# A change to a kernel

A Trainium2 kernel in raw Bass. Each change is traced through the code before it is run; then its result is given, and at the end why.

## The inputs

From the reference program:

~~~python
kernel_name = 'mk_seq_preln_d1_jaxref_r8_92be91'
_drawn_inputs = setup_inputs
def setup_inputs(seed: int=0):
    np.random.seed(seed)
    _w = jnp.asarray
    def _L0_attn_setup():
        import jax, jax.numpy as jnp
        import numpy as np
        B, L, D = (2, 256, 256)
        H, HK = (32, 8)
        HD = D // H
        W = 128
        key = jax.random.key(seed)
        ks = jax.random.split(key, 5)
        s = 1.0 / np.sqrt(D).astype(np.float32)
        return {'x': jax.random.normal(ks[0], (B, L, D), jnp.float32), 'wq': jax.random.normal(ks[1], (D, D), jnp.float32) * s, 'wk': jax.random.normal(ks[2], (D, HK * HD), jnp.float32) * s, 'wv': jax.random.normal(ks[3], (D, HK * HD), jnp.float32) * s, 'wo': jax.random.normal(ks[4], (D, D), jnp.float32) * s}
    _L0_attn_in = _L0_attn_setup()
    def _L0_ffn_setup():
        import jax, jax.numpy as jnp
        import numpy as np
        E, TOPK, H, I, NSH = (8, 2, 256, 640, 2)
        B, S = (2, 128)
        key = jax.random.key(seed)
        ks = jax.random.split(key, 8)
        sc = 0.02
        return {'x': jax.random.normal(ks[0], (B, S, H), dtype=jnp.float32), 'w_router': jax.random.normal(ks[1], (E, H), dtype=jnp.float32), 'wg': jax.random.normal(ks[2], (E, I, H), dtype=jnp.float32) * sc, 'wu': jax.random.normal(ks[3], (E, I, H), dtype=jnp.float32) * sc, 'wd': jax.random.normal(ks[4], (E, H, I), dtype=jnp.float32) * sc, 'sg': jax.random.normal(ks[5], (NSH, I, H), dtype=jnp.float32) * sc, 'su': jax.random.normal(ks[6], (NSH, I, H), dtype=jnp.float32) * sc, 'sd': jax.random.normal(ks[7], (NSH, H, I), dtype=jnp.float32) * sc}
    _L0_ffn_in = _L0_ffn_setup()
    _d = {'L0_attn_x': _L0_attn_in['x'], 'L0_attn_wq': _L0_attn_in['wq'], 'L0_attn_wk': _L0_attn_in['wk'], 'L0_attn_wv': _L0_attn_in['wv'], 'L0_attn_wo': _L0_attn_in['wo'], 'L0_ffn_w_router': _L0_ffn_in['w_router'], 'L0_ffn_wg': _L0_ffn_in['wg'], 'L0_ffn_wu': _L0_ffn_in['wu'], 'L0_ffn_wd': _L0_ffn_in['wd'], 'L0_ffn_sg': _L0_ffn_in['sg'], 'L0_ffn_su': _L0_ffn_in['su'], 'L0_ffn_sd': _L0_ffn_in['sd']}
    _x0 = _d['L0_attn_x']
    _d['L0_attn_x'] = jax.random.normal(jax.random.fold_in(jax.random.key(seed), 1), (2, 1024, 256), dtype=_x0.dtype)
    del _x0
    return _d
def setup_inputs(seed=0):
    import zlib
    import numpy as np
    out = dict(_drawn_inputs(seed))
    spreads = {}
    factors = {'L0_ffn_w_router': 3.41, 'L0_ffn_wg': 2.991, 'L0_ffn_wu': 2.963, 'L0_ffn_wd': 2.961}
    for name, (base, spread) in spreads.items():
        noise = np.random.default_rng([zlib.crc32(name.encode()), seed]).standard_normal(out[name].shape)
        drawn = base * np.exp(spread * noise) if base else spread * noise
        out[name] = jnp.asarray(drawn.astype(out[name].dtype))
    for name, factor in factors.items():
        out[name] = (out[name] * factor).astype(out[name].dtype)
    return out
~~~

## The kernel

This version passes the check below. Parts that the changes do not touch are left out, as marked.

~~~python
from contextlib import ExitStack
import numpy as np
import concourse.bass as bass
from concourse import mybir
P = 128
B, L, D = 2, 1024, 256
T = B * L
NT = T // P
H, KV, HD = 32, 8, 8
REP = H // KV
BAND = 128
E, TOPK, I, NSH = 8, 2, 640, 2
KD = D // P
KI = I // P
NC = 4
CT = T // NC
# ... lines 17 to 27 left out
NTILE = TOPK * T // P + E
NSLOT = NTILE * P
# ... lines 30 to 39 left out
I32 = mybir.dt.int32
U32 = mybir.dt.uint32
ds = bass.ds
QC, KT = L // 512, L // P
# ... lines 44 to 69 left out
def build(nc, x, wq, wk, wv, wo, wr, wexp, wsh, out):
    q_scr = nc.dram_tensor("q_scr", [PARTS, NG, HD, REP * L], BF16).ap()
    k_scr = nc.dram_tensor("k_scr", [PARTS, NG * HD, L], BF16).ap()
# ... lines 73 to 75 left out
    xn_scr = nc.dram_tensor("xn_scr", [T + P, D], F32).ap()
    ctx = ExitStack()
    with ctx:
        def sb(name, shape, dt=F32):
            return ctx.enter_context(nc.sbuf_tensor(name, shape, dt))[tuple(slice(None) for _ in shape)]
        def sem(name):
            return ctx.enter_context(nc.semaphore(name))
        xres = sb("xres", [P, NT, D])
        ident = sb("ident", [P, P])
        stats = sb("stats", [P, TPC, 6])
        meanvar = sb("meanvar", [P, TPC, 2])
        rstd = sb("rstd", [P, TPC])
        wo_sb = sb("wo_sb", [P, KD, D])
        wr_sb = sb("wr_sb", [P, KD, E])
        logits = sb("logits", [P, NT, E])
        rt = sb("rt", [P, 10, NT, E])
        per_t = sb("per_t", [P, 8, NT])
        per_e = sb("per_e", [P, 6, E])
        token_less_T = sb("token_less_T", [P, NT])
        slot_w = sb("slot_w", [P, NTILE])
        slot_from = sb("slot_from", [P, NTILE], I32)
        slot_to = sb("slot_to", [P, NTILE], I32)
        slot_f = sb("slot_f", [P, NTILE])
        row_no = sb("row_no", [P, NTILE])
        column = sb("column", [P, P])
        now_from = sb("now_from", [P, 2], I32)
        now_to = sb("now_to", [P, 2], I32)
# ... lines 103 to 108 stand in the diff
        tile_starts = sb("tile_starts", [P, NTILE + 1])
        prio = sb("prio", [P, NT, E])
        selb = sb("selb", [P, NT, E], BF16)
        before = sb("before", [P, P], BF16)
        onesb = sb("onesb", [P, P], BF16)
        WEXP = BLOCKS * BW
        WSLOT = 2 * WEXP
        ARENA = 29952
        fence = sb("fence", [P, 2 * WSLOT + ARENA])
        start = nc.sbuf_base - 4 * (2 * WSLOT + ARENA)
        def at(name, shape, dt, word):
            return nc.alloc_sbuf_tensor_at(name, shape, dt, offset=start + 4 * word)[tuple(slice(None) for _ in shape)]
        wr_all = at("wr_all", [P, WSLOTS, BLOCKS, 2, BW], F32R, 0)
        arena = at("arena", [P, ARENA], F32, 2 * WSLOT)
        X2, HSH = 2 * WSLOT, 2 * WSLOT + 2 * KD * T
        HR = 3
        x2T = at("x2T", [P, 2, KD, T], F32R, 2 * WSLOT + X2)
        hsh = at("hsh", [P, HR, 2, CT], F32R, 2 * WSLOT + HSH)
        w_staged = wr_all[:, 1, 1:3]
# ... lines 128 to 147 left out
        tile_hot = [carve(2 * NT * NTILE).rearrange("p (t v j) -> p t v j", t=NT, v=2), None]
        from_tile = carve(NT * (NTILE + 1)).rearrange("p (t j) -> p t j", t=NT)
        cmp = carve(NTILE * E).rearrange("p (j e) -> p j e", e=E)
        assert top[0] <= ring_end
        top[0] = ring_end
        tile_hot[1] = carve(2 * NT * NTILE).rearrange("p (t v j) -> p t v j", t=NT, v=2)
# ... lines 154 to 185 left out
        flag = carve(1).bitcast(I32)
# ... lines 187 to 189 left out
        zero = carve(D)
# ... lines 191 to 202 left out
        w_in, const = sem("w_in"), sem("const")
        dve_step, pool_step = sem("dve_step"), sem("pool_step")
        a_xn, a_tp, a_xT, a_proj, a_v, a_vsb = (sem(n) for n in ("a_xn", "a_tp", "a_xT", "a_proj", "a_v", "a_vsb"))
        a_p0, a_rem, a_p1, a_p2 = (sem(n) for n in ("a_p0", "a_rem", "a_p1", "a_p2"))
        qk_stored = [sem("qk_stored0"), sem("qk_stored1")]
        shift_stored = sem("shift_stored")
        m_in, m_scores, m_free, m_t, m_shift = (sem(n) for n in ("m_in", "m_scores", "m_free", "m_t", "m_shift"))
        m_step = sem("m_step")
        st_in = [sem("st_in0"), sem("st_in1")]
        s_ready, s_free, masked, p_free, acc_free = (sem(n) for n in ("s_ready", "s_free", "masked", "p_free", "acc_free"))
        v_staged = sem("v_staged")
        o_stored = [sem("o_stored0"), sem("o_stored1")]
        c_in, c_oT, c_proj, c_xn, c_kept, c_tp = (sem(n) for n in ("c_in", "c_oT", "c_proj", "c_xn", "c_kept", "c_tp"))
        c_xT, c_xTc, c_lg, c_lsb = (sem(n) for n in ("c_xT", "c_xTc", "c_lg", "c_lsb"))
        r_exp, r_sel, r_rank, r_hot, r_table, r_tiles, r_index = (sem(n) for n in (
            "r_exp", "r_sel", "r_rank", "r_hot", "r_table", "r_tiles", "r_index"))
        w_raw, w_stored = [sem("w_raw0"), sem("w_raw1")], [sem("w_stored0"), sem("w_stored1")]
        w_hi, w_split, w_ready = sem("w_hi"), sem("w_split"), sem("w_ready")
        w_loaded = [sem(f"w_loaded{n}") for n in range(WSLOTS)]
        c_xlo, s_hi, s_split, e_xlo, e_hThi, r_pos, r_pos_hot, r_place = (sem(n) for n in (
            "c_xlo", "s_hi", "s_split", "e_xlo", "e_hThi", "r_pos", "r_pos_hot", "r_place"))
        s_gu, s_act, s_hid, s_down, s_out = (sem(n) for n in ("s_gu", "s_act", "s_hid", "s_down", "s_out"))
        e_in = [sem("e_in0"), sem("e_in1")]
# ... lines 226 to 232 stand in the diff
        x_in = [sem(f"x_in{c}") for c in range(NC)]
        a_sq, a_norm, u_norm, u_top, u_root, u_row, u_bias, u_flag = (sem(n) for n in (
            "a_sq", "a_norm", "u_norm", "u_top", "u_root", "u_row", "u_bias", "u_flag"))
# ... lines 236 to 242 stand in the diff
        QK_STORE = 16 * 3
        STACK_IN = 16 * 2 * PARTS
        PAIR_IN = STACK_IN + 16
        block = ctx.enter_context(nc.Block())
        def wait_apart(eng, what, value):
            eng.wait_ge(what, value)
            eng.sem_inc(apart, 1)
        def layernorm(eng, src, dst, base, n0, xn_done, round_):
            n = n0
            for t in range(TPC):
                nc.vector.bn_stats(stats[:, t, :], src(t)).then_inc(dve_step, 1)
                n += 1
            for t in range(TPC):
                wait_apart(eng, dve_step, base + n0 + t + 1)
                nc.vector.bn_aggr(meanvar[:, t, :], stats[:, t, :]).then_inc(dve_step, 1)
                n += 1
            eng.wait_ge(dve_step, base + n)
            nc.vector.tensor_scalar(rstd[:, :], meanvar[:, :, 1], EPS, None, ALU.add).then_inc(ln_var, 1)
            eng.wait_ge(ln_sd, round_)
            nc.vector.reciprocal(rstd[:, :], rstd[:, :]).then_inc(dve_step, 1)
            n += 1
            eng.wait_ge(dve_step, base + n)
            for t in range(TPC):
                last = nc.vector.tensor_scalar(dst(t), src(t), meanvar[:, t, 0:1], rstd[:, t:t + 1],
                                               ALU.subtract, ALU.mult)
# ... lines 268 to 272 left out
        LEAST_PAIRS = TOPK * T // P // 2
        def for_pairs(eng, ahead, body):
            pairs = eng.value_load(last_pairs[0:1, 0:1], min_val=LEAST_PAIRS - 2, max_val=NTILE // 2 - 2)
            with eng.Fori(0, LEAST_PAIRS - ahead) as i:
                body(i)
            with eng.Fori(LEAST_PAIRS - ahead, NTILE // 2 - ahead) as i:
                with eng.If(pairs > i + (ahead - 2)):
                    body(i)
            return pairs
        @block.sync
        def _(sp):
            for one in (*qk_stored, m_scores, shift_stored, *o_stored, c_proj, c_kept, m_shift, s_hid, s_out, e_xT,
                        e_hid, e_hT, e_y, e_xlo, e_mm, *w_stored, a_vsb, a_normax, c_lsb):
                sp.sem_inc(one, FIRST)
            sp.sem_inc(w_split, 2)
            for c in range(NC):
                sp.dma_start(xres[:, c * TPC:(c + 1) * TPC, :],
                             x[c * CT:(c + 1) * CT, :].rearrange("(t p) d -> p t d", p=P)).then_inc(x_in[c], 16)
            sp.wait_ge(zero_ready, 1)
            for n in range(2):
# ... lines 293 to 300 stand in the diff
                    sp.dma_start(q_dst[r * 24:(r + 1) * 24, :, :],
                                 q_scr[:, ds(n, 1)].rearrange("a o d x -> (o a) d x")).then_inc(sems, 16)
                    sp.dma_start(k_dst[r * 24:(r + 1) * 24, :],
                                 k_scr[r, ds(n * HD, HD), :].unsqueeze(0).to_broadcast([PARTS, HD, L])) \
                        .then_inc(sems, 16)
            for c in range(NC):
                b, qc = divmod(c, QC)
                for m in range(3):
                    sp.wait_ge(a_p2, c * 3 + m + 1)
                    r0, r = (b * (H * HD) + m * P, P) if m < 2 else (b * (KV * HD), KV * HD)
                    rows = (q_rows if m < 2 else k_scr)[:, r0:r0 + r, qc * CT:(qc + 1) * CT]
                    sp.dma_start(rows.rearrange("a r t -> r a t"), parts[0:r, qc, m, :, :]).then_inc(qk_stored[qc], 16)
                if c == QC:
                    for n in range(QC):
                        sp.wait_ge(qk_stored[n], QK_STORE + FIRST)
                    sp.wait_ge(const, N_CONST)
                    for n in range(2):
                        load_stack(n, qst[:, n], kst[:, n], st_in[n])
            for qc in range(QC):
                sp.wait_ge(qk_stored[qc], B * QK_STORE + FIRST)
            sp.wait_ge(shift_stored, 32 + FIRST)
            def load_shift(n, s):
                sp.dma_start(qst[ROWS:ROWS + SHIFT_ROWS, s, :, :],
                             shift_scr[ds(n, 1)].rearrange("o a (h t) q -> (o a) h (t q)", h=REP)).then_inc(st_in[s], 16)
            sp.wait_ge(u_flag, 1)
            with sp.If(sp.value_load(flag[0:1, 0:1], min_val=0, max_val=1) > 0):
                with sp.Fori(0, NG) as n:
# ... lines 328 to 330 left out
                    sp.dma_start(shift_scr[ds(n, 1)].rearrange("o a r q -> r (o a) q"), shift[0:REP * KT, :, :]) \
# ... lines 332 to 336 left out
            with sp.Else():
                for n in range(2):
                    sp.sem_inc(st_in[n], 16)
# ... lines 340 to 342 left out
            def store_acc(n, qc):
                sp.wait_ge(acc_free, n * QC + (2 + qc + 1))
                for h in range(REP):
                    sp.dma_start(o_scr[qc, ds(n, 1), h, :, :].rearrange("o r t -> (o r) t"),
                                 osb[32 * h:32 * h + 2 * HD, qc, :]).then_inc(o_stored[qc], 16)
            def load_raw(n, blocks, first):
                for p in range(2):
                    sp.wait_ge(w_split, n * 2 + (p + 1))
                    sp.dma_start(raw[:, p, :], blocks[ds(n * 2 + (p - first), 1)].rearrange("o p n -> (o p) n")) \
                        .then_inc(w_raw[p], 16)
            def store_split(n):
                for p in range(2):
                    sp.wait_ge(w_split, n * 2 + (p + 3))
                    sp.dma_start(w_scr[ds(n * 2 + p, 1)].rearrange("o p w n -> (o p) (w n)"),
# ... lines 357 to 391 left out
            sp.wait_ge(p_free, (NG + 1) * UNITS)
            for qc in range(QC):
                sp.wait_ge(o_stored[qc], 16 * REP * NG + FIRST)
            for p in range(2):
                sp.wait_ge(w_stored[p], 16 * SPLIT_PAIRS + FIRST)
            def load_expert(e):
                n = slot_of(e)
                for k in range(BLOCKS):
                    sp.dma_start(wr_all[:, n, k].rearrange("p w n -> p (w n)").bitcast(F32),
                                 w_scr[e * BLOCKS + k].rearrange("p w n -> p (w n)")).then_inc(w_loaded[n], 16)
                    sp.wait_ge(w_loaded[n], 16 * (e // WSLOTS * BLOCKS + k + 1))
                sp.sem_inc(w_ready, 1)
            load_expert(0)
            def store_rows(c):
                sp.wait_ge(s_out, c * TPC + TPC + FIRST)
                sp.dma_start(out[c * CT:(c + 1) * CT, :].rearrange("(t p) d -> p t d", p=P),
                             xres[:, c * TPC:(c + 1) * TPC, :]).then_inc(row_out[c], 16)
            for c in range(NC - 1):
                store_rows(c)
# ... lines 411 to 417 stand in the diff
            store_rows(NC - 1)
            for e in range(2, WSLOTS):
                load_expert(e)
            for e in range(WSLOTS, E):
                tiles = sp.value_load(tile_end[0:1, e - WSLOTS:e - WSLOTS + 1], min_val=0, max_val=NTILE)
# ... lines 423 to 429 stand in the diff
            def step(ins):
                n[0] += 1
                ins.then_inc(pool_step, 1)
                pool.wait_ge(pool_step, n[0])
            step(nc.gpsimd.memset(ident[:, :], 0.0))
# ... lines 435 to 440 stand in the diff
                                             base=0, pattern=[[-rows, 32]], channel_multiplier=1))
                nc.gpsimd.affine_select(out=headsum[:, w, :], in_=headsum[:, w, :], compare_op=ALU.is_ge, fill=0.0,
                                        base=rows - 1, pattern=[[rows, 32]], channel_multiplier=-1) \
                    .then_inc(first_const, 1)
            step(nc.gpsimd.memset(vaug[:, :, :, :], 0.0))
            nc.gpsimd.memset(vaug[:, :, :, HD:2 * HD], 1.0).then_inc(first_const, 1)
            nc.gpsimd.memset(qst[:, :, :, :].bitcast(F32), 0.0).then_inc(const, 1)
            nc.gpsimd.memset(kst[:, :, :], 1.0).then_inc(const, 1)
            nc.gpsimd.memset(ones_row[:, :], 1.0).then_inc(const, 1)
            step(nc.gpsimd.memset(before[:, :], 1.0))
            nc.gpsimd.affine_select(out=before[:, :], in_=before[:, :], compare_op=ALU.is_gt, fill=0.0, base=0,
                                    pattern=[[1, P]], channel_multiplier=-1).then_inc(const, 1)
# ... lines 453 to 458 stand in the diff
                           allow_small_or_imprecise_dtypes=True).then_inc(const, 1)
            nc.gpsimd.iota(token_less_T[:, :], [[P, NT]], base=-T, channel_multiplier=1,
# ... lines 461 to 466 stand in the diff
            step(nc.gpsimd.memset(bandmask[:, :], MASKED))
            step(nc.gpsimd.affine_select(out=bandmask[:, :], in_=bandmask[:, :], compare_op=ALU.is_gt, fill=0.0,
                                         base=(KT - 1) * P, pattern=[[-1, wide]], channel_multiplier=1))
            nc.gpsimd.affine_select(out=bandmask[:, :], in_=bandmask[:, :], compare_op=ALU.is_ge, fill=0.0,
                                    base=BAND - (KT - 1) * P, pattern=[[1, wide]], channel_multiplier=-1) \
                .then_inc(band_ready, 1)
            with pool.Fori(0, NG) as n_:
                for u in range(UNITS):
                    for qt, own in masked_tiles(u):
                        wait_apart(pool, s_free, n_ * NGR + (2 + last_group(u) + 1))
                        c0 = u * REP % RING
                        ap = prob[:, c0:c0 + REP, qt * P:(qt + 1) * P]
                        last = nc.gpsimd.affine_select(
                            out=ap, in_=ap, compare_op=ALU.is_ge if own else ALU.is_gt, fill=0.0, base=0,
                            pattern=[[0, REP], [-1 if own else 1, P]], channel_multiplier=1 if own else -1)
                        last.then_inc(masked, 1)
            def stage(dst, src, n):
                nc.gpsimd.tensor_copy(dst, src).then_inc(now_ix, 1)
                wait_apart(pool, now_ix, n)
            def gather(j, p, n):
                need = pool.value_load(tile_need[0:1, ds(j, 1)], min_val=1, max_val=E)
                wait_apart(pool, w_ready, need)
                stage(now_from[:, p:p + 1], slot_from[:, ds(j, 1)], n)
# ... lines 490 to 507 stand in the diff
            for p in range(2):
                pool.wait_ge(e_tx, p + 1)
                gather(p + 2, p, p + 3)
            for c in range(NC):
                pool.wait_ge(row_out[c], 16)
            def pair_rows(i):
                for p in range(2):
# ... lines 515 to 524 stand in the diff
            def root(n):
                act.wait_ge(ln_var, n)
                nc.scalar.activation(rstd[:, :], rstd[:, :], ACT.Sqrt).then_inc(ln_sd, 1)
            def xT1_out(c):
                act.wait_ge(a_tp, c + 1)
                for k in range(KD):
                    nc.scalar.copy(x1T[:, c % 2, k, :], ps[:, k, :]).then_inc(a_xT, 1)
            def first_parts(c):
                qc = c % QC
                act.wait_ge(qk_stored[qc], c // QC * QK_STORE + FIRST)
                for m in range(3):
                    r = P if m < 2 else KV * HD
                    act.wait_ge(a_proj, c * 3 + m + 1)
                    nc.scalar.copy(parts[0:r, qc, m, 0, :], ps[0:r, 2 + m, :]).then_inc(a_p0, 1)
                    act.wait_ge(a_p0, c * 3 + m + 1)
                    nc.scalar.activation(squares[0:r, qc, m, :], parts[0:r, qc, m, 0, :], ACT.Square).then_inc(a_sq, 1)
                    act.wait_ge(a_rem, c * 3 + m + 1)
                    nc.scalar.copy(parts[0:r, qc, m, 1, :], rem[0:r, qc, m, :]).then_inc(a_p1, 1)
            for dst, w in ((wq_sb, wq), (wk_sb, wk), (wv_sb, wv), (wo_sb, wo), (wr_sb, wr)):
# ... lines 544 to 556 left out
            act.sem_inc(p_free, UNITS)
            with act.Fori(0, NG) as n:
                for k, (c, m) in enumerate(GROUPS):
# ... lines 560 to 565 left out
            def x2_out(c):
                act.wait_ge(c_tp, c + 1)
                for k in range(KD):
                    nc.scalar.copy(x2T[:, 0, k, ds(c * CT, CT)], ps[:, 6 + k, :]).then_inc(c_xT, 1)
                act.dma_start(xn_scr[ds(c * CT, CT), :].rearrange("(t p) d -> p t d", p=P), xnc).then_inc(c_kept, 16)
# ... lines 571 to 587 left out
            nc.scalar.activation(rt[:, 0, :, :], logits[:, :, :], ACT.Exp, scale=-1.0).then_inc(r_exp, 1)
            shared(NC - 1, False)
            def xT_out(j, p):
                act.wait_ge(e_tx, j + 1)
                nc.scalar.copy(xsT[:, p, 0], ps[:, 7, 0:D].rearrange("p (k t) -> p k t", k=KD)).then_inc(e_xT, 1)
            def hT_out(j, p):
                act.wait_ge(e_th, j + 1)
                nc.scalar.copy(hidT[:, p, 0].rearrange("p k t -> p (k t)"),
                               ps[:, 4:6, :].rearrange("p b n -> p (b n)")[:, 0:I]).then_inc(e_hThi, 1)
            def gate(j, p):
                act.wait_ge(e_gu, j + 1)
                nc.scalar.activation(gact[:, p, :], ps[:, 0:3, :].rearrange("p b n -> p (b n)")[:, 0:I], ACT.Silu) \
                    .then_inc(e_act, 1)
            xT_out(0, 0)
            gate(0, 0)
            xT_out(1, 1)
            def pair(i):
                for p in range(2):
                    j = i * 2 + p
# ... lines 607 to 613 stand in the diff
            hT_out(j + 1, 1)
        @block.vector
        def _(dve):
# ... lines 617 to 623 stand in the diff
                layernorm(dve, lambda t: xres[:, c * TPC + t, :], lambda t: xn1[:, c % 2, t, :], c * A_LN, 0, a_xn, c + 1)
            def last_parts(c):
                b, qc = divmod(c, QC)
                for m in range(3):
                    r = P if m < 2 else KV * HD
                    dve.wait_ge(a_p0, c * 3 + m + 1)
                    nc.vector.tensor_tensor(rem[0:r, qc, m, :], ps[0:r, 2 + m, :], parts[0:r, qc, m, 0, :],
                                            ALU.subtract).then_inc(a_rem, 1)
                    dve.wait_ge(a_p1, c * 3 + (m + 1 + 3))
                    nc.vector.tensor_tensor(parts[0:r, qc, m, 2, :], rem[0:r, qc, m, :], parts[0:r, qc, m, 1, :],
                                            ALU.subtract).then_inc(a_p2, 1)
                dve.wait_ge(a_v, c + 1)
                nc.vector.tensor_copy(vaug[:, b * KV:(b + 1) * KV, qc * TPC:(qc + 1) * TPC, 0:HD],
                                      ps[:, 5, 0:TPC * KV * HD].rearrange("p (t g d) -> p g t d", t=TPC, g=KV)) \
                    .then_inc(a_vsb, 1)
                dve.wait_ge(a_norm, c + 1)
                nc.vector.reduce_max(norms[0:96, c:c + 1], ps[0:96, 6, :], AX).then_inc(a_normax, 1)
            norm1(0)
            norm1(1)
# ... lines 643 to 649 left out
            dve.wait_ge(const, N_CONST)
# ... lines 651 to 655 left out
            nc.vector.tensor_tensor(norm_row[0:1, 2:3], norm_row[0:1, 0:1], norm_row[0:1, 1:2], ALU.mult) \
                .then_inc(u_step, 1)
            dve.wait_ge(u_step, 2)
            nc.vector.tensor_scalar(norm_row[0:1, 2:3], norm_row[0:1, 2:3], SCALE * SCALE * ROUNDING, 1e30,
                                    ALU.mult, ALU.min).then_inc(u_top, 1)
# ... lines 661 to 663 left out
            nc.vector.tensor_scalar(flag[0:1, :], norm_row[0:1, 4:5], -1.0, 1.0, ALU.mult, ALU.add).then_inc(u_flag, 1)
            nc.vector.scalar_tensor_tensor(out=norm_row[0:1, 5:6], in0=norm_row[0:1, 3:4], scalar=-1.0,
                                           in1=norm_row[0:1, 4:5], op0=ALU.mult, op1=ALU.mult).then_inc(u_flag, 1)
            dve.wait_ge(u_shift, 1)
            nc.vector.tensor_copy(shift_by[:, :], ps[:, 7, 128:129]).then_inc(u_bias, 1)
            base = NC * A_DVE
            dve.wait_ge(u_flag, 2)
            with dve.If(dve.value_load(flag[0:1, 0:1], min_val=0, max_val=1) > 0):
                dve.wait_ge(band_ready, 1)
                with dve.Fori(0, NG) as g:
                    for q in range(REP * KT):
                        wait_apart(dve, m_scores, g * (REP * KT) + (q + 1) + FIRST)
                        w0 = (KT - 1 - q % KT) * P
                        nc.vector.tensor_tensor_reduce(
                            out=maxjunk[:, q % 2, :], in0=ps[:, 2 * (q % 2):2 * (q % 2) + 2, :].rearrange("p b n -> p (b n)"),
                            in1=bandmask[:, w0:w0 + L], scale=1.0, scalar=-3.0e38, op0=ALU.add, op1=ALU.max,
# ... lines 680 to 682 left out
                    nc.vector.tensor_scalar(shift[0:REP * KT, 0, :], ps[0:REP * KT, 7, 0:P], -1.0, None, ALU.mult) \
                        .then_inc(m_step, 1)
                    dve.wait_ge(m_step, g + 1)
                    nc.vector.scalar_tensor_tensor(out=shift[0:REP * KT, 1, :], in0=ps[0:REP * KT, 7, 0:P], scalar=-1.0,
                                                   in1=shift[0:REP * KT, 0, :], op0=ALU.mult, op1=ALU.subtract) \
                        .then_inc(m_shift, 1)
            def stage_values(g, s):
                nc.vector.tensor_copy(vst[:, s, :, :], vaug[:, ds(g, 1), :, :].rearrange("p o t c -> p (o t) c")) \
# ... lines 691 to 719 left out
            def x_rows(c, t):
                return xres[:, ds(c * TPC + t, 1), :].rearrange("p o d -> p (o d)")
            first_base = base
# ... lines 723 to 728 left out
            def normalize(c):
                dve.wait_ge(dve_step, c * C_DVE + (first_base + INVERT))
                nc.vector.tensor_tensor(numer, numer, denom, ALU.mult).then_inc(c_oT, 1)
            def new_rows(c):
                n = INVERT
                for t in range(TPC):
                    dve.wait_ge(c_proj, c * 2 + (t // 2 + 1 + FIRST))
                    nc.vector.tensor_tensor(x_rows(c, t), x_rows(c, t), ps[:, 6 + t // 2, t % 2 * D:(t % 2 + 1) * D],
                                            ALU.add).then_inc(dve_step, 1)
# ... lines 738 to 743 left out
            def xT_copy(c):
# ... lines 745 to 748 left out
                nc.vector.tensor_tensor(x2T[:, 1, :, ds(c * CT, CT)], xTc, x2T[:, 0, :, ds(c * CT, CT)].bitcast(F32),
                                        ALU.subtract).then_inc(c_xlo, 1)
            def logits_out(c):
                dve.wait_ge(c_lg, c + 1)
                nc.vector.tensor_scalar(logits[:, ds(c * TPC, TPC), :],
# ... lines 754 to 756 left out
            def shared(c, more, routing=()):
                if more:
                    invert(c + 1, 0)
                for q in range(STEPS):
                    dve.wait_ge(s_act, c * STEPS + (q + 1))
                    nc.vector.tensor_tensor(hsf[:, q % 2, :], gsh[:, q % 2, :], ps[:, 2 * (q % 2) + 1, :], ALU.mult) \
# ... lines 763 to 779 left out
                for t in range(TPC):
                    nc.vector.tensor_tensor(x_rows(c, t), x_rows(c, t), ps[:, 4 + t // 2, t % 2 * D:(t % 2 + 1) * D],
                                            ALU.add).then_inc(s_out, 1)
# ... lines 783 to 791 left out
            base += NC * C_DVE
            count = [base]
            def link(ins):
                count[0] += 1
                ins.then_inc(dve_step, 1)
                dve.wait_ge(dve_step, count[0])
# ... lines 798 to 801 left out
            def best(s, m, one):
                link(nc.vector.reduce_max(m, s, AX))
                link(nc.vector.tensor_tensor(eq, s, over(m), ALU.is_equal))
                link(nc.vector.tensor_tensor(eq, eq, prio[:, :, :], ALU.mult))
                link(nc.vector.reduce_max(top, eq, AX))
                link(nc.vector.tensor_tensor(one, eq, over(top), ALU.is_equal))
            def select_first():
                dve.wait_ge(r_exp, 1)
                link(nc.vector.tensor_scalar(score, rt[:, 0], 1.0, None, ALU.add))
                link(nc.vector.reciprocal(score, score))
                best(score, m1, first)
            def select_second():
                link(nc.vector.scalar_tensor_tensor(out=s2, in0=first, scalar=-4.0, in1=score, op0=ALU.mult, op1=ALU.add))
                best(s2, m2, second)
                link(nc.vector.tensor_tensor(sel, first, second, ALU.add))
                nc.vector.tensor_copy(selb[:, :, :], sel).then_inc(r_sel, 1)
            def weigh():
                link(nc.vector.tensor_tensor(wsum, m1, m2, ALU.add))
                link(nc.vector.reciprocal(wsum, wsum))
                link(nc.vector.tensor_tensor(w1, m1, wsum, ALU.mult))
                link(nc.vector.tensor_tensor(w2, m2, wsum, ALU.mult))
# ... lines 823 to 825 left out
            def count_rows():
# ... lines 827 to 830 left out
                for sh in (1, 2, 4, 8):
                    link(nc.vector.tensor_copy(scan[1 - a][:, 0:sh], scan[a][:, 0:sh]))
                    link(nc.vector.tensor_tensor(scan[1 - a][:, sh:NT], scan[a][:, sh:NT], scan[a][:, 0:NT - sh], ALU.add))
# ... lines 834 to 836 left out
            def count_tiles():
# ... lines 838 to 845 left out
                for sh in (1, 2, 4):
                    link(nc.vector.tensor_copy(pair[1 - a][:, 0:sh], pair[a][:, 0:sh]))
                    link(nc.vector.tensor_tensor(pair[1 - a][:, sh:E], pair[a][:, sh:E], pair[a][:, 0:E - sh], ALU.add))
                    a = 1 - a
                assert a == 1
                link(nc.vector.tensor_tensor(first_slot, ends, ntile, ALU.subtract))
                link(nc.vector.tensor_scalar(first_slot, first_slot, float(P), None, ALU.mult))
            def place():
                rank = ps[:, 6, 0:NT * E].rearrange("p (t e) -> p t e", t=NT)
                link(nc.vector.tensor_tensor(pre, pre, first_slot.unsqueeze(1).to_broadcast([P, NT, E]), ALU.add))
                nc.vector.tensor_tensor(pre, pre, rank, ALU.add).then_inc(r_place, 1)
                dve.wait_ge(r_place, 1)
                for slot, one in ((slot0, first), (slot1, second)):
                    link(nc.vector.tensor_tensor(eq, pre, one, ALU.mult))
                    link(nc.vector.reduce_sum(slot, eq, AX))
            def count_tiles_and_place():
                count_tiles()
                place()
            def tiles():
# ... lines 865 to 870 stand in the diff
                link(nc.vector.tensor_scalar(slot_f[:, :], steps[:, :], 2.0, ends[:, E - 1:E], ALU.mult, ALU.is_lt))
                link(nc.vector.reduce_sum(pair_f, slot_f[:, :], AX))
                nc.vector.tensor_scalar(last_pairs[:, :], pair_f, -2.0, None, ALU.add).then_inc(r_tiles, 1)
                link(nc.vector.tensor_scalar(slot_f[:, :], tile_ef[:, :], float(WSLOTS - 2), -float(WSLOTS), ALU.is_ge, ALU.mult))
                link(nc.vector.tensor_scalar(slot_w[:, :], tile_ef[:, :], float(2 * WSLOTS - 2), -float(WSLOTS), ALU.is_ge,
                                             ALU.mult))
# ... lines 877 to 883 stand in the diff
                link(nc.vector.tensor_tensor(from_tile, over_tiles(slot, NTILE + 1),
                                             tile_starts[:, :].unsqueeze(1).to_broadcast([P, NT, NTILE + 1]), ALU.is_ge))
                link(nc.vector.reduce_sum(tile_no, from_tile[:, :, 1:], AX))
                nc.vector.scalar_tensor_tensor(out=slot, in0=tile_no, scalar=-float(P), in1=slot, op0=ALU.mult, op1=ALU.add) \
                    .then_inc(r_pos, 1)
                link(nc.vector.tensor_tensor(hot[:, :, 1, :], from_tile[:, :, 0:NTILE], from_tile[:, :, 1:], ALU.subtract))
                link(nc.vector.tensor_tensor(hot[:, :, 0, :], hot[:, :, 1, :], over_tiles(token_less_T[:, :], NTILE), ALU.mult))
                nc.vector.tensor_tensor(hot[:, :, 1, :], hot[:, :, 1, :], over_tiles(w, NTILE), ALU.mult).then_inc(r_hot, 1)
            def place_rows(k):
                if k == 0:
                    dve.wait_ge(row_out[1], 16)
                    dve.wait_ge(row_out[2], 16)
                else:
                    dve.wait_ge(c_kept, 16 * NC + FIRST)
                dve.wait_ge(r_pos, k + 1)
                nc.vector.tensor_tensor(pos_hot[k], column[:, :].unsqueeze(1).to_broadcast([P, NT, P]),
                                        (slot0, slot1)[k].unsqueeze(2).to_broadcast([P, NT, P]), ALU.is_equal) \
                    .then_inc(r_pos_hot, 1)
            def slot_table():
                dve.wait_ge(r_table, TOPK)
                link(nc.vector.tensor_copy(slot_w[:, :], ps[:, 6, NTILE:2 * NTILE]))
                link(nc.vector.tensor_scalar(slot_f[:, :], ps[:, 6, 0:NTILE], 0.0, None, ALU.is_equal))
                link(nc.vector.tensor_tensor(slot_f[:, :], slot_f[:, :], row_no[:, :], ALU.mult))
                link(nc.vector.tensor_tensor(slot_f[:, :], slot_f[:, :], ps[:, 6, 0:NTILE], ALU.add))
                nc.vector.tensor_scalar(slot_to[:, :], slot_f[:, :], float(T), None, ALU.add).then_inc(r_index, 1)
                nc.vector.tensor_scalar(slot_from[:, :], ps[:, 6, 0:NTILE], float(T), None, ALU.add).then_inc(r_index, 1)
# ... lines 910 to 916 left out
            def up(j, p):
                dve.wait_ge(e_act, j + 1)
                nc.vector.tensor_tensor(hid[:, p, :], gact[:, p, :],
                                        ps[:, 0:3, :].rearrange("p b n -> p (b n)")[:, I:2 * I], ALU.mult) \
# ... lines 921 to 931 left out
            def y_out(j, p):
                dve.wait_ge(e_mm, j + 1 + FIRST)
                wait_apart(dve, y_free, j + 1)
                nc.vector.tensor_scalar(ysb[:, p, :], ps[:, 6, 0:D], slot_w[:, ds(j, 1)], None, ALU.mult).then_inc(e_y, 1)
# ... lines 936 to 952 left out
        def _(pe):
# ... lines 954 to 991 left out
            pe.wait_ge(const, N_CONST)
# ... lines 993 to 996 left out
            with pe.If(pe.value_load(flag[0:1, 0:1], min_val=0, max_val=1) > 0):
# ... lines 998 to 1083 left out
            def slot_products(k):
# ... lines 1085 to 1088 left out
                for t in range(NT):
                    last = nc.tensor.matmul(ps[:, 6, 0:2 * NTILE], pos_hot[k][:, t, :],
# ... lines 1091 to 1094 left out
            def shared_up(c, q):
                pe.wait_ge(s_hid, c * STEPS + max(q - 1, 0) + FIRST)
                for half in range(2):
                    o = half * I + (q % KI) * P
                    for k in range(KD):
                        for w, v in PRODUCTS:
                            last = nc.tensor.matmul(ps[:, 2 * (q % 2) + half, :], wr_all[:, q // KI, k, w, o:o + P],
                                                    x2T[:, v, k, ds(c * CT, CT)], start=(k == 0 and w + v == 0),
# ... lines 1103 to 1120 left out
                    shared_up(c, q)
                    if more and q == 4:
                        project(c + 1)
                    if not more and q == 2:
                        ranks()
                    if q >= 2:
                        shared_down(c, q - 2)
                    if not more and q in (7, 8):
                        slot_products(q - 7)
                    if more and q == 7:
                        transpose_rows(c + 1)
                    if more and q == 9:
                        router(c + 1)
                shared_down(c, STEPS - 2)
                shared_down(c, STEPS - 1)
            project(0)
            transpose_rows(0)
            router(0)
            pe.wait_ge(w_split, (E + NSH) * BLOCKS + 2)
# ... lines 1140 to 1146 stand in the diff
                for k in range(KD):
                    last = nc.tensor.transpose(ps[:, 7, k * P:(k + 1) * P], xsb[:, p, k * P:(k + 1) * P], ident[:, :])
                last.then_inc(e_tx, 1)
            PIECES = [(n0, min(512, 2 * I - n0)) for n0 in range(0, 2 * I, 512)]
            def slot_tile(j):
                return pe.value_load(tile_slot[0:1, ds(j, 1)], min_val=0, max_val=WSLOTS - 1)
            def routed_up_first(j, p, slot, later=True):
                pe.wait_ge(e_xlo, j + 1 + FIRST)
                if later:
                    pe.wait_ge(e_act, j)
                routed_up(p, slot, PIECES[0:1])
            def routed_up(p, slot, pieces):
                for n0, n in pieces:
                    for k in range(KD):
                        for w, v in PRODUCTS:
                            last = nc.tensor.matmul(ps[:, n0 // 512, 0:n], xsT[:, p, v, k, :],
                                                    wr_all[:, ds(slot, 1), k, w, n0:n0 + n].rearrange("p o n -> p (o n)"),
                                                    start=(k == 0 and w + v == 0),
                                                    stop=(k == KD - 1 and (w, v) == PRODUCTS[-1]))
# ... lines 1166 to 1173 left out
            def routed_down(j, p, slot):
                pe.wait_ge(e_hT, j + 1 + FIRST)
                pe.wait_ge(e_y, j + FIRST)
                for k in range(KI):
                    for w, v in PRODUCTS:
                        last = nc.tensor.matmul(ps[:, 6, 0:D], hidT[:, p, v, k, :],
                                                wr_all[:, ds(slot, 1), 2, w, k * D:(k + 1) * D].rearrange("p o n -> p (o n)"),
# ... lines 1181 to 1214 left out
def kernel(**inputs):
    import concourse.bacc as bacc
    from concourse.bass_utils import run_bass_kernel_spmd
    def expert_layout(gate, up, down):
# ... lines 1219 to 1221 left out
        gu = np.concatenate([g, u], axis=3).reshape(n, KD, P, BW)
        d = down.transpose(0, 2, 1).reshape(n, KI, P, D).transpose(0, 2, 1, 3).reshape(n, 1, P, BW)
        return np.concatenate([gu, d], axis=1).reshape(n * BLOCKS, P, BW)
    a = {k[3:]: np.asarray(v) for k, v in inputs.items()}
    arrays = {
        "x": a["attn_x"].reshape(T, D),
        "wq": a["attn_wq"].reshape(D, KV, REP, HD).transpose(0, 1, 3, 2).reshape(D, D),
         "wk": a["attn_wk"], "wv": a["attn_wv"], "wo": a["attn_wo"],
        "w_router": a["ffn_w_router"].T,
# ... lines 1231 to 1236 left out
    args.append(nc.dram_tensor("out", (T + P, D), F32, kind="ExternalOutput").ap())
    build(nc, *args)
    r = run_bass_kernel_spmd(nc, [arrays], core_ids=[0])
    return r.results[0]["out"][:T].reshape(_OUT[0])
~~~

## The check

Each version is built for the chip and then run in the instruction-level simulator with its race detector on. The run must end, and the outputs must be finite and agree with the reference within bounds. A version can fail by a data race, a semaphore race, a deadlock, NaN or inf, wrong values, a read of memory that it has not written, or a refusal by the build. The simulator fills memory that was never written with NaN and refuses most reads of bytes that still belong to an earlier tile. The race detector takes semaphore waits and drains, with what follows from them, as order. Queue order serves between TensorE's matmuls and transposes, except in the row-tile case below; on another engine it does not order a compute instruction's write after an earlier compute instruction's read, whatever the distance. It also counts as data races, when nothing orders them, two engines on one PSUM bank and 32-partition quadrant, reads included; two matmuls from different row tiles of one tiling mode into one bank and quadrant; and two Pool instructions in which different Q7 cores both read or both write the same 16 partitions, the cores being counted from each operand's start partition. A wait on an engine's compute instruction covers its earlier compute instructions. Most reads of SBUF or PSUM bytes last written under another tensor's name are refused, padding included.

## Change 1, to the kernel above

~~~diff
--- before.py
+++ after.py
@@ -103,6 +103,9 @@
         tile_ef = sb("tile_ef", [P, NTILE])
         tile_slot = sb("tile_slot", [P, NTILE], I32)
         tile_need = sb("tile_need", [P, NTILE], I32)
+        tile_after = sb("tile_after", [P, NTILE], I32)
+        tile_first = sb("tile_first", [P, NTILE])
+        adds_before = sb("adds_before", [P, NTILE])
         last_pairs = sb("last_pairs", [P, 1], I32)
         tile_end = sb("tile_end", [P, E], I32)
         steps = sb("steps", [P, NTILE])
@@ -226,7 +229,8 @@
         e_tx, e_xT, e_gu, e_act, e_hid, e_th, e_hT, e_mm, e_y = (sem(n) for n in (
             "e_tx", "e_xT", "e_gu", "e_act", "e_hid", "e_th", "e_hT", "e_mm", "e_y"))
         row_out = [sem(f"row_out{c}") for c in range(NC)]
-        e_added, y_free, now_ix, padded = sem("e_added"), sem("y_free"), sem("now_ix"), sem("padded")
+        e_added = [sem("e_added0"), sem("e_added1")]
+        y_free, now_ix = sem("y_free"), sem("now_ix")
         apart = sem("apart")
         ln_var, ln_sd = sem("ln_var"), sem("ln_sd")
         first_const, zero_ready, ident_ready = sem("first_const"), sem("zero_ready"), sem("ident_ready")
@@ -236,7 +240,7 @@
         u_shift, u_step, a_normax = sem("u_shift"), sem("u_step"), sem("a_normax")
         band_ready = sem("band_ready")
         N_FIRST = 4
-        N_CONST = 11
+        N_CONST = 13
         A_LN = 2 * TPC + 1 + TPC - 1
         A_DVE = A_LN
         C_DVE = 4 + TPC + 2 * TPC + 1 + TPC - 1
@@ -293,8 +297,6 @@
                 sp.dma_start(shift_scr[n * 8:(n + 1) * 8].rearrange("n a r q -> (n a r) q")
                              .rearrange("(p x) q -> p (x q)", p=P),
                              zero.bitcast(BF16)[:, 0:512]).then_inc(shift_stored, 16)
-            for rows in (xn_scr, out):
-                sp.dma_start(rows[T:T + P, :], zero).then_inc(padded, 16)
             q_rows = q_scr.rearrange("a n d (h l) -> a (n d h) l", l=L)
             def load_stack(n, q_dst, k_dst, sems):
                 for r in range(PARTS):
@@ -411,7 +413,7 @@
             sp.wait_ge(c_lsb, NC + FIRST)
             sp.wait_ge(c_kept, 16 * NC + FIRST)
             sp.wait_ge(r_table, TOPK)
-            sp.wait_ge(r_tiles, 4)
+            sp.wait_ge(r_tiles, 5)
             for p in range(2):
                 sp.wait_ge(e_in[p], 16)
             load_expert(1)
@@ -423,7 +425,8 @@
                 sp.wait_ge(e_mm, tiles + FIRST)
                 load_expert(e)
             pairs = sp.value_load(last_pairs[0:1, 0:1], min_val=LEAST_PAIRS - 2, max_val=NTILE // 2 - 2)
-            wait_apart(sp, e_added, pairs * 32 + 64)
+            for p in range(2):
+                wait_apart(sp, e_added[p], pairs * 16 + 48)
         @block.gpsimd
         def _(pool):
             n = [0]
@@ -435,6 +438,9 @@
             nc.gpsimd.affine_select(out=ident[:, :], in_=ident[:, :], compare_op=ALU.not_equal, fill=1.0, base=0,
                                     pattern=[[-1, P]], channel_multiplier=1).then_inc(ident_ready, 1)
             nc.gpsimd.memset(zero[:, :], 0.0).then_inc(zero_ready, 1)
+            pool.wait_ge(zero_ready, 1)
+            for p, rows in enumerate((xn_scr, out)):
+                pool.dma_start(rows[T:T + P, :], zero).then_inc(e_added[p], 16)
             step(nc.gpsimd.memset(headsum[:, :, :], 1.0))
             for w, rows in enumerate((REP * HD, HD)):
                 step(nc.gpsimd.affine_select(out=headsum[:, w, :], in_=headsum[:, w, :], compare_op=ALU.is_ge, fill=0.0,
@@ -453,6 +459,9 @@
             nc.gpsimd.memset(onesb[:, :], 1.0).then_inc(const, 1)
             nc.gpsimd.iota(steps[:, :], [[1, NTILE]], base=0, channel_multiplier=0,
                            allow_small_or_imprecise_dtypes=True).then_inc(const, 1)
+            nc.gpsimd.memset(tile_first[:, :], 1.0).then_inc(const, 1)
+            nc.gpsimd.iota(adds_before[:, :].rearrange("p (i a) -> p i a", a=2), [[16, NTILE // 2], [16, 2]], base=0,
+                           channel_multiplier=0, allow_small_or_imprecise_dtypes=True).then_inc(const, 1)
             nc.gpsimd.iota(row_no[:, :], [[0, NTILE]], base=0, channel_multiplier=1,
                            allow_small_or_imprecise_dtypes=True).then_inc(const, 1)
             nc.gpsimd.iota(column[:, :], [[1, P]], base=0, channel_multiplier=0,
@@ -461,6 +470,8 @@
                            allow_small_or_imprecise_dtypes=True).then_inc(const, 1)
             nc.gpsimd.iota(tile_starts[:, :], [[P, NTILE + 1]], base=0, channel_multiplier=0,
                            allow_small_or_imprecise_dtypes=True).then_inc(const, 1)
+            for p in range(2):
+                pool.wait_ge(e_added[p], 16)
             nc.gpsimd.iota(prio[:, :, :], [[0, NT], [-1, E]], base=E, channel_multiplier=0,
                            allow_small_or_imprecise_dtypes=True).then_inc(const, 1)
             wide = (2 * KT - 1) * P
@@ -490,18 +501,20 @@
                 nc.gpsimd.indirect_dma_start(
                     out=xsb[:, p, :], out_offset=None, in_=xn_scr,
                     in_offset=bass.IndirectOffsetOnAxis(ap=now_from[:, p:p + 1].bitcast(U32), axis=0)).then_inc(e_in[p], 16)
-            def add(j, p, n):
+            def add(j, i, p, n):
                 pool.wait_ge(e_y, j + 1 + FIRST)
                 stage(now_to[:, p:p + 1], slot_to[:, ds(j, 1)], n)
+                after = pool.value_load(tile_after[0:1, ds(j, 1)], min_val=16, max_val=16 * (NTILE // 2 + 1))
+                wait_apart(pool, e_added[1 - p], after)
                 nc.gpsimd.indirect_dma_start(
                     out=out, in_=ysb[:, p, :], in_offset=None, compute_op=ALU.add,
-                    out_offset=bass.IndirectOffsetOnAxis(ap=now_to[:, p:p + 1].bitcast(U32), axis=0)).then_inc(e_added, 16)
-                pool.wait_ge(e_added, j * 16 + 16)
+                    out_offset=bass.IndirectOffsetOnAxis(ap=now_to[:, p:p + 1].bitcast(U32), axis=0)) \
+                    .then_inc(e_added[p], 16)
+                pool.wait_ge(e_added[1 - p], i * 16 + (16 * p + 16))
                 pool.sem_inc(y_free, 1)
             pool.wait_ge(c_kept, 16 * NC + FIRST)
-            pool.wait_ge(padded, 32)
             pool.wait_ge(r_index, 2)
-            pool.wait_ge(r_tiles, 4)
+            pool.wait_ge(r_tiles, 5)
             pool.wait_ge(row_out[0], 16)
             gather(0, 0, 1)
             gather(1, 1, 2)
@@ -515,10 +528,10 @@
                     j = i * 2 + p
                     pool.wait_ge(e_tx, j + 3)
                     gather(j + 4, p, i * 4 + (p * 2 + 5))
-                    add(j, p, i * 4 + (p * 2 + 6))
+                    add(j, i, p, i * 4 + (p * 2 + 6))
             pairs = for_pairs(pool, 2, pair_rows)
             for j in range(4):
-                add(pairs * 2 + j, j % 2, pairs * 4 + (j + 5))
+                add(pairs * 2 + j, pairs + j // 2, j % 2, pairs * 4 + (j + 5))
         @block.scalar
         def _(act):
             act.sem_inc(s_free, 2)
@@ -607,7 +620,7 @@
                     hT_out(j, p)
                     gate(j + 1, 1 - p)
                     xT_out(j + 2, p)
-            act.wait_ge(r_tiles, 4)
+            act.wait_ge(r_tiles, 5)
             j = for_pairs(act, 1, pair) * 2 + 2
             hT_out(j, 0)
             gate(j + 1, 1)
@@ -617,7 +630,7 @@
             dve.sem_inc(m_free, 2)
             dve.sem_inc(a_p1, 3)
             dve.sem_inc(acc_free, 2)
-            dve.sem_inc(y_free, 2)
+            dve.sem_inc(y_free, 1)
             nc.vector.memset(squares[KV * HD:P, :, 2, :], 0.0).then_inc(first_const, 1)
             def norm1(c):
                 dve.wait_ge(x_in[c], 16)
@@ -865,6 +878,9 @@
                 link(nc.vector.tensor_tensor(cmp, ends.unsqueeze(1).to_broadcast([P, NTILE, E]),
                                              steps[:, :].unsqueeze(2).to_broadcast([P, NTILE, E]), ALU.is_le))
                 link(nc.vector.reduce_sum(tile_ef[:, :], cmp, AX))
+                link(nc.vector.tensor_tensor(tile_first[:, 1:], tile_ef[:, 1:], tile_ef[:, 0:NTILE - 1], ALU.not_equal))
+                nc.vector.scalar_tensor_tensor(out=tile_after[:, :], in0=tile_first[:, :], scalar=16.0, in1=adds_before[:, :],
+                                               op0=ALU.mult, op1=ALU.add).then_inc(r_tiles, 1)
                 link(nc.vector.tensor_scalar(tile_ef[:, :], tile_ef[:, :], float(E - 1), None, ALU.min))
                 nc.vector.tensor_scalar(tile_need[:, :], tile_ef[:, :], 1.0, None, ALU.add).then_inc(r_tiles, 1)
                 nc.vector.tensor_copy(tile_end[:, :], ends).then_inc(r_tiles, 1)
@@ -877,7 +893,7 @@
                 link(nc.vector.tensor_tensor(slot_f[:, :], slot_f[:, :], slot_w[:, :], ALU.add))
                 link(nc.vector.tensor_tensor(slot_f[:, :], slot_f[:, :], tile_ef[:, :], ALU.add))
                 nc.vector.tensor_scalar(tile_slot[:, :], slot_f[:, :], 2.0, None, ALU.add).then_inc(r_tiles, 1)
-                dve.wait_ge(r_tiles, 4)
+                dve.wait_ge(r_tiles, 5)
             def slot_rows(k):
                 slot, w, tile_no, hot = (slot0, slot1)[k], (w1, w2)[k], wsum, tile_hot[k]
                 over_tiles = lambda v, n: v.unsqueeze(2).to_broadcast([P, NT, n])
@@ -1140,7 +1156,7 @@
             with pe.Fori(0, NC - 1) as c:
                 shared(c, True)
             shared(NC - 1, False)
-            pe.wait_ge(r_tiles, 4)
+            pe.wait_ge(r_tiles, 5)
             def routed_xT(j, p, half):
                 pe.wait_ge(e_in[p], half * 16 + 16)
                 pe.wait_ge(e_xlo, j + FIRST)
~~~

### Trace

1. The diff, in order.
 - New SBUF tensors `tile_after` (I32), `tile_first` and `adds_before`, each `[P, NTILE]`.
 - `e_added` becomes two semaphores; `padded` goes.
 - `N_CONST` goes from 11 to 13.
 - SP loses the two pad stores. Pool issues them on `e_added[0]` and `e_added[1]` and waits for them before the `prio` iota.
 - Five `r_tiles` waits go from 4 to 5.
 - The final SP wait covers both parities.
 - Pool gains a memset, an iota, and a new `add(j, i, p, n)` with a register wait.
 - The initial `y_free` goes from 2 to 1.
 - `tiles()` gains two Vector instructions.

2. Space. NTILE = 2*2048/128 + 8 = 40, so growth is 480 bytes per partition. Fence: WEXP = 3*1280 taking BLOCKS as KD+1 = 3, WSLOT = 7680, 2*7680 + 29952 = 45312 words = 181,248 bytes. `xres` is 16,384, `rt` 5120, `wo_sb` 2048. The remaining printed small tensors, with the new 480, make 5928. The total is 210,728 bytes plus small alignment, against about 208 KiB = 212,992, the usable SBUF the Trainium skill's SBUF page gives for trn2. It fits.

3. Counts. Two new instructions carry `.then_inc(const, 1)`, the memset of `tile_first` and the iota of `adds_before`: 11 + 2 = 13. In `tiles()` the increments of `r_tiles` are `tile_after`, `tile_need`, `tile_end`, `last_pairs` and `tile_slot`: five. `link` counts itself, so `dve_step` stays consistent.

4. Are the new tables written before they are read? Vector passes `dve.wait_ge(const, N_CONST)` early, so Pool's memset and iota precede it. `tile_first[:, 1:]` is overwritten under `link`, which waits; column 0 keeps 1.0. The next instruction reads `tile_first` and `adds_before` and writes int32 `tile_after`. The in-place min on `tile_ef` comes after the linked comparison that read it. Pool loads `tile_after` after `r_tiles >= 5`. All operands are SBUF, starting at partition 0, fp32 inputs.

5. Values. `adds_before[2i+a] = 16i + 16a`, so `after` = 16i + 16a + 16*first. The pad leaves both semaphores at 16. The add for tile 2i completes at `e_added[0]` = 16i+32; tile 2i+1 completes at `e_added[1]` = 16i+32.
 - j=0: after = 16 on `e_added[1]`, met by the pad.
 - j=1, same expert: 16 on `e_added[0]`, already met, so adds 0 and 1 may overlap.
 - j=2, first of an expert: 16+16 = 32 on `e_added[1]`, which is tile 1 complete.
 - j=21 (i=10, a=1), first: 160+16+16 = 192 on `e_added[0]`, and tile 20 completes at 160+32 = 192.
 - j=39, first: 304+16+16 = 336 = 16*(20+1), the stated maximum. The minimum is 16, at j=0, or at j=1 or j=2 when not first.

6. What is in flight? After issuing add j, Pool waits `e_added[1 - p] >= i*16 + (16 * p + 16)`. For p=0 this is 16i+16, tile 2i-1 complete; for p=1 it is 16i+32, tile 2i complete. So add j-1 has completed after issue j, and when add j+1 issues only add j may be open. Each semaphore therefore has at most one DMA in flight, which avoids the hazard the Trainium skill's DMA page warns about when two DMAs in flight share a semaphore; partial increments of two transfers cannot mix.

7. Can two overlapping adds touch one row of `out`? The same page says an accumulate overlapping another access of the same bytes loses data, so the rows matter. Overlap happens only where `tile_ef` is equal in neighbouring tiles. Within one expert a token appears once: `select_second` subtracts 4 times the first choice, so its two experts differ. Empty slots go to row T + `row_no`, distinct within a tile. Slots fill contiguously per expert, so only an expert's last tile has empties, and its open predecessor is full. The next tile is a first tile and waits.

8. Unused tiles past the end have `tile_ef` = 8 before the min, so two of them would count as one expert and share pad rows. How many run? The pair count is the number of `steps` with 2*step < total, so at most one unused tile executes, when the total is odd. It differs from expert 7's tile and is marked first. The minimum of 16 pairs matches at least 32 used tiles. Closed. A detector that took each scatter as touching all of `out` would object here; the printed lines do not show that.

9. `y_free` and `ysb`. `y_out(j)` waits for j+1. Starting from 1, that needs adds 0..j-1 issued and, by step 6, add j-2 completed, the last reader of `ysb[:, p]`. `y_out(0)` passes at 1. `now_to[:, p]` is restaged for j after add j-2 completed: safe too.

10. Does the stricter gate deadlock? `y_out(j+1)` now needs add j issued, hence `gather(j+4)`, hence `e_tx >= j+3` and the expert loaded. ACT runs `xT_out(j+2)` before `hT_out(j+1)`, so tile j+2's transpose precedes the matmul that `y_out(j+1)` awaits anyway. For the weights, `load_expert(e)` with e >= WSLOTS needs tiles of e-WSLOTS finished; matmuls through tile j+1 do not need `y_out(j+1)`. Printed `range(2, WSLOTS)` and the split of the arena suggest at least three slots; with every expert owning a tile, e-3 ends by tile j+1, so e_mm reaches it. The inner PE and Vector pair orders are left out, yet this chain rests on printed waits.

11. Pads. Pool waits `zero_ready` before reading `zero`, and the stores are both on Pool's queue, the same kind as the later scatters. `pool.wait_ge(e_added[p], 16)` stands before the `prio` iota that raises `const`, so later reuse of `zero` by engines passing `const` is ordered, and gathers from `xn_scr[T:]` and adds to `out[T:]` come after it. The removed `padded` wait is thus replaced by an earlier one.

12. Tail. With R = `pairs`, the four last adds use i = R, R, R+1, R+1. The end value is 16 + 16*(R+2) = 16R+48, what SP waits for on each parity.

13. Weighing: the riskiest new access is the overlap of two scatter-adds into `out`. It is closed by `tile_first` through `wait_apart(pool, e_added[1 - p], after)` across experts and by distinct tokens within one. No certain fault remains; the forecast is a pass, with the treatment of indirect writes by the detector and the unseen pair orders as residual risk.

Verdict before the run: it passes the check (chance of passing: 82 in 100).

### Result

The version passed the check. It also gave the right result on a Trainium2 chip.

## Why change 1 passed

A near version failed with a data race:

~~~text
RaceCondition: Single-core race (core 0)
WRITE(arena_50) without proper synchronization with prior op READ(arena_50) that updates e_added0 to 16, but this WRITE only waited on e_added0 >= 0. The prior op is SDMA packets on SWDGE queue 0 (qPoolDynamic) engines 0,1,2,3,4,5,6,7,8,9,10,11,12,13,14,15 (#0 on engine 0).
Prior Instruction I-669 :  PL DMACopy wait:S[zero_ready]>=1 out=[dt.float32@xn_scr_set+524288:[[256, 128], [1, 256]]] in=[dt.float32@arena_50_set+28621:[[29952, 128], [1, 256]]] queue=qPoolDynamic mode=Copy oob_is_err=True cce_op=AluOpType.bypass single_packet=False ant_dge_precooked=False  update:S[e_added0]+=16
[cut]
~~~

From that version to this one:

~~~diff
--- before.py
+++ after.py
@@ -471,4 +471,6 @@
             nc.gpsimd.iota(tile_starts[:, :], [[P, NTILE + 1]], base=0, channel_multiplier=0,
                            allow_small_or_imprecise_dtypes=True).then_inc(const, 1)
+            for p in range(2):
+                pool.wait_ge(e_added[p], 16)
             nc.gpsimd.iota(prio[:, :, :], [[0, NT], [-1, E]], base=E, channel_multiplier=0,
                            allow_small_or_imprecise_dtypes=True).then_inc(const, 1)
@@ -512,6 +514,4 @@
                 pool.sem_inc(y_free, 1)
             pool.wait_ge(c_kept, 16 * NC + FIRST)
-            for p in range(2):
-                pool.wait_ge(e_added[p], 16)
             pool.wait_ge(r_index, 2)
             pool.wait_ge(r_tiles, 5)
~~~

The easiest place to break is the lifetime of `zero`, a piece of `arena` that is reused later. The change moves the pad stores to Pool, where both DMAs read `zero`; their completion is counted on `e_added[p]`, and the `padded` semaphore is gone.

In the passing version `pool.wait_ge(e_added[p], 16)` stands before the `prio` iota, whose `.then_inc(const, 1)` is one of the 13 that `N_CONST` demands. An engine that passes `wait_ge(const, N_CONST)` therefore follows both DMA reads.

The near version differs only in having that loop after `pool.wait_ge(c_kept, 16 * NC + FIRST)`. Its message names I-669, the store from `arena_50` to `xn_scr` that updates `e_added0` to 16, and a WRITE of `arena_50` that "only waited on e_added0 >= 0". The message as printed does not name the writing instruction; it is likely a later reuse of the arena by an engine ordered through `const`. Reaching `const` then proved nothing about the DMA's read.

The rule comes from the message: a compute instruction's write over bytes that a DMA reads needs that DMA's completion in its order. The Trainium skill's DMA page likewise gives the full increment of 16 as the sign that the transfer is done.

The trace in hindsight. The forecast was right. Step 11 decided it: it named the wait before the `prio` iota as what orders later reuse of `zero`; the near version has that wait only later, after the one on `c_kept`. Steps 5, 6, 7 and 9 closed the overlapping adds.



The recounts hold: 210,728 bytes, 13 for `const`, five for `r_tiles`, 192 at tile 20, 336 at tile 39, 16R+48 at the end.

Step 10 guessed at least three weight slots and that every expert owns a tile; the value of `WSLOTS` and the inner pair orders are left out. The run settles, for these inputs, that no deadlock occurred, that the detector accepts the overlapping scatters, and that the chip's result was right.

To carry over. When a DMA's source buffer is reused later and its completion wait is moved or its semaphore merged, check that the wait still precedes the signal on which the later writers of that buffer rely, not merely the readers of the DMA's destination.
